# A change to a kernel

A Trainium2 kernel in raw Bass. Each change is traced through the code before it is run; then its result is given, and at the end why.

## The inputs

From the reference program:

~~~python
kernel_name = 'mk_adj_ffn_d2_adj_r2_071bc0'
~~~

The reference program's inputs, by name, type and shape:

~~~text
x: float32 [128, 128, 128]
adj: float32 [128, 128]
L0_gnn_w1_loop: float32 [128, 128]
L0_gnn_w1_neigh: float32 [128, 128]
L0_gnn_b1: float32 [128]
L0_gnn_w2_loop: float32 [128, 128]
L0_gnn_w2_neigh: float32 [128, 128]
L0_gnn_b2: float32 [128]
L0_ffn_U_i: float32 [128, 128]
L0_ffn_V_i: float32 [128, 128]
L0_ffn_b_i: float32 [128]
L0_ffn_U_f: float32 [128, 128]
L0_ffn_V_f: float32 [128, 128]
L0_ffn_b_f: float32 [128]
L0_ffn_U_c: float32 [128, 128]
L0_ffn_V_c: float32 [128, 128]
L0_ffn_b_c: float32 [128]
L0_ffn_U_o: float32 [128, 128]
L0_ffn_V_o: float32 [128, 128]
L0_ffn_b_o: float32 [128]
L1_gnn_Wc: float32 [128, 128]
L1_gnn_bc: float32 [128]
L1_gnn_g1: float32 [128]
L1_gnn_be1: float32 [128]
L1_gnn_Wq: float32 [128, 128]
L1_gnn_Wk: float32 [128, 128]
L1_gnn_Wv: float32 [128, 128]
L1_gnn_Wo: float32 [128, 128]
L1_gnn_bo: float32 [128]
L1_gnn_g2: float32 [128]
L1_gnn_be2: float32 [128]
L1_gnn_W1: float32 [128, 256]
L1_gnn_b1: float32 [256]
L1_gnn_W2: float32 [256, 128]
L1_gnn_b2: float32 [128]
L1_gnn_g3: float32 [128]
L1_gnn_be3: float32 [128]
L1_ffn_Wr: float32 [128, 8]
L1_ffn_W1s: float32 [128, 512]
L1_ffn_b1s: float32 [512]
L1_ffn_W2s: float32 [512, 128]
L1_ffn_b2s: float32 [128]
L1_ffn_W1p: float32 [8, 128, 512]
L1_ffn_b1p: float32 [8, 512]
L1_ffn_W2p: float32 [8, 512, 128]
L1_ffn_b2p: float32 [8, 128]
~~~

## The kernel

This version passes the check below. Parts that the changes do not touch are left out, as marked.

~~~python
from contextlib import ExitStack
import concourse.bass as bass
from concourse import mybir
P = 128
G = 2
GROUP = G * P
BANK = 512
LANES = 4
SLOTS = 2
PAIR = LANES // SLOTS * G
HEADS = 4
HD = P // HEADS
EXPERTS = 8
# ... lines 14 to 17 left out
TILE = 512
SUB = TILE // P
TOKENS = P * P
# ... lines 21 to 27 stand in the diff
BF16 = mybir.dt.bfloat16
U32 = mybir.dt.uint32
I32 = mybir.dt.int32
ALU = mybir.AluOpType
ACT = mybir.ActivationFunctionType
AX = mybir.AxisListType
def build(nc, t):
    B, N, D = t["x"].shape
    assert B == N == D == P
    J = B // (G * LANES)
    ctx = ExitStack()
    with ctx:
        def sb(name, shape, dt=F32):
            return ctx.enter_context(nc.sbuf_tensor(name, shape, dt))
        sems = {}
        def sem(name, *which):
            key = "_".join([name, *map(str, which)])
            if key not in sems:
                sems[key] = ctx.enter_context(nc.semaphore(key))
            return sems[key]
        psum = ctx.enter_context(nc.psum_tensor("psum", [P, 8, BANK], F32))
# ... lines 49 to 90 left out
        def rises(step, s):
            return sem(PLACE[step][0], s)
        def at(step, s, n):
            name, per_pass, k = PLACE[step]
            return sem(name, s), nth(n, per_pass, k) + (1 if name in AHEAD else 0)
        def bank(s, k):
            return psum[:, 4 * s + k, :]
# ... lines 98 to 101 left out
        def lane(s, k, n=1):
            at_col = (s * 16 + k) * GROUP
            return room[:, at_col:at_col + n * GROUP]
# ... lines 105 to 114 left out
        states = sb("states", [P, N + 1, B])
# ... lines 116 to 127 left out
        gate_v = sb("gate_v", [P, 3, P])
        w2_gnn = sb("w2_gnn", [P, 2, P])
        up_w = sb("up_w", [P, 1 + EXPERTS, FF])
        down_w = sb("down_w", [P, 1 + EXPERTS, FC, P])
# ... lines 132 to 138 stand in the diff
        def row(name):
            return row_b[:, ROWS.index("L1_gnn_" + name), :].unsqueeze(1).to_broadcast([P, G, P])
        adj = sb("adj", [P, P])
        adj_t = sb("adj_t", [P, P])
        lap_t = sb("lap_t", [P, P])
        ident = sb("ident", [P, P])
        ident_h = sb("ident_h", [P, P], BF16)
        ones = sb("ones", [P, P])
        mask_add = sb("mask_add", [P, HEADS, P], BF16)
        row_any = sb("row_any", [P, P])
        sc = sb("sc", [P, 16])
        expert_no = sb("expert_no", [P, PAIR, EXPERTS])
        head_col = sb("head_col", [P, HEADS])
        half_neg = sb("half_neg", [P, G])
# ... lines 153 to 160 stand in the diff
        rstd = sb("rstd", [P, 2 * LANES, G])
        top = sb("top", [P, LANES, 2, G * HEADS])
        inv_sum = sb("inv_sum", [P, LANES, G, HEADS])
# ... lines 164 to 168 left out
        token_no = sb("token_no", [P, B], I32)
        before = sb("before", [P, P], BF16)
# ... lines 171 to 187 left out
        def _(sp):
            sp.dma_start(adj[:], t["adj"]).then_inc(sem("adj_loaded"), 16)
            for name in ("L0_gnn_w1_loop", "L0_gnn_w1_neigh", "L0_gnn_w2_loop", "L0_gnn_w2_neigh"):
                sp.dma_start(W[name][:], t[name]).then_inc(sem("l0_loaded"), 16)
            for k, name in enumerate(("L0_gnn_b1", "L0_gnn_b2")):
                sp.dma_start(col_b[:, k:k + 1], t[name].unsqueeze(1)).then_inc(sem("l0_loaded"), 16)
# ... lines 194 to 211 left out
            for s in range(LANES):
                sp.wait_ge(sem("x1_stored", s), 16 * J + 1)
            def load_x1(s, b):
                sp.dma_start(squares(lane(s, 0)), x1_dram[:, b, :]).then_inc(sem("c_x1_in", s), 16)
            def store_y(s, b, count):
                sp.wait_ge(sem("e_y", s), count)
# ... lines 218 to 233 left out
            for s in range(SLOTS):
                sp.wait_ge(sem("scattered", s), 16 * PAIR * TOP * J)
# ... lines 236 to 242 left out
            for s in range(LANES):
                sp.wait_ge(sem("out_stored", s), 16 * J + 1)
            with sp.Fori(0, TILES // SLOTS) as j:
                (read,) = early(sp, at("m_ids", 0, j)[1])
                for s in range(SLOTS):
                    at_row = sp.value_load(tile_at[0:1, bass.ds(j * SLOTS + s, 1)], min_val=0, max_val=EXPERTS * REGION)
                    sp.wait_ge(rises("m_ids", s), read)
                    sp.dma_start(routed[:, s, :, :], routed_dram[bass.ds(at_row, TILE), :].rearrange(
                        "(a p) d -> p a d", p=P)).then_inc(sem("m_rows_in", s), 16)
        @block.gpsimd
        def _(pool):
            nc.gpsimd.memset(ident[:], 0.0).then_inc(sem("p_zero"), 1)
            nc.gpsimd.memset(ones[:], 1.0)
            nc.gpsimd.memset(ones_h[:], 1.0)
            nc.gpsimd.memset(half_neg[:], -0.5)
# ... lines 258 to 264 stand in the diff
            spots = iter(range(64))
            for name, count in AHEAD.items():
# ... lines 267 to 272 stand in the diff
                           allow_small_or_imprecise_dtypes=True)
            nc.gpsimd.iota(next_row[:], pattern=[[REGION, EXPERTS]], base=0, channel_multiplier=0,
                           allow_small_or_imprecise_dtypes=True).then_inc(sem("d_counted"), 1)
            pool.wait_ge(sem("p_zero"), 2)
            nc.gpsimd.affine_select(out=head_col[:], in_=ones[:, 0:HEADS], compare_op=ALU.is_gt, fill=0.0, base=1,
                                    pattern=[[-HD, HEADS]], channel_multiplier=1)
            nc.gpsimd.iota(padding[:, :, ROW - 1].bitcast(I32), pattern=[[P, SUB]], base=TOKENS, channel_multiplier=1)
            nc.gpsimd.affine_select(out=before[:], in_=ones_h[:], compare_op=ALU.is_gt, fill=0.0, base=0,
                                    pattern=[[1, P]], channel_multiplier=-1)
            nc.gpsimd.affine_select(out=ident[:], in_=ident[:], compare_op=ALU.not_equal, fill=1.0, base=0,
                                    pattern=[[-1, P]], channel_multiplier=1).then_inc(sem("ident"), 1)
            pool.wait_ge(sem("ident"), 1)
            nc.gpsimd.affine_select(out=head_col[:], in_=head_col[:], compare_op=ALU.is_gt, fill=0.0, base=HD,
                                    pattern=[[HD, HEADS]], channel_multiplier=-1)
            nc.gpsimd.tensor_copy(ident_h[:], ident[:]).then_inc(sem("consts"), 1)
            def inverse_deviation(tag, s, n):
                pool.wait_ge(*at(tag + "_moments", s, n))
                k = of_norm(tag, s)
                nc.gpsimd.tensor_tensor(rstd[:, k, :], moments[:, k, :, 1], eps_tile[:], ALU.add).then_inc(rises(tag + "_var", s), 1)
                pool.wait_ge(*at(tag + "_var", s, n))
                nc.gpsimd.tensor_tensor(rstd[:, k, :], rstd[:, k, :], half_neg[:], ALU.pow).then_inc(rises(tag + "_rstd", s), 1)
            def vector_sum(tag, s, n, ready, out, a, b):
                pool.wait_ge(*ready)
                nc.gpsimd.tensor_tensor(squares(out), squares(a), b, ALU.add).then_inc(rises(tag, s), 1)
            def carry_wait_pool(k):
                return nc.gpsimd.tensor_tensor(starts[:, k:k + 1], ones[:, 0:1], ones[:, 0:1], ALU.mult)
            for s in range(LANES):
                inverse_deviation("a1", s, 1)
            with pool.Fori(0, J - 1) as j:
                for s in range(LANES):
                    inverse_deviation("a1", s, j + 2)
                for s in range(LANES):
# ... lines 305 to 310 stand in the diff
            pool.dma_start(up_w[:, 0, :], t["L1_ffn_W1s"]).then_inc(sem("l1_loaded"), 16)
            pool.dma_start(up_w[:, 1:, :], t["L1_ffn_W1p"].rearrange("e p f -> p e f")).then_inc(sem("l1_loaded"), 16)
# ... lines 313 to 315 left out
            with nc.allow_non_contiguous_dma(reason="small bias columns"):
                pool.dma_start(up_b[:, 0, :], t["L1_ffn_b1s"].rearrange("(c p) -> p c", p=P)).then_inc(sem("l1_loaded"), 16)
                pool.dma_start(up_b[:, 1:, :], t["L1_ffn_b1p"].rearrange("e (c p) -> p e c", p=P)).then_inc(sem("l1_loaded"), 16)
                for k in range(2):
                    pool.dma_start(col_b[:, 5 + k:6 + k], t["L1_gnn_b1"][k * P:(k + 1) * P].unsqueeze(1)).then_inc(sem("l1_loaded"), 16)
            pool.dma_start(down_b[0:EXPERTS, :], t["L1_ffn_b2p"]).then_inc(sem("l1_loaded"), 16)
# ... lines 322 to 327 stand in the diff
                nc.gpsimd.tensor_copy(squares(lane(s, 6)),
                                      states[:, 1:, bass.ds(b0, G)].rearrange("p n b -> p b n")).then_inc(sem("c_hs", s), 1)
            def scatter(pair, b):
                for k in range(TOP):
                    pool.indirect_dma_start(
                        routed_dram, bass.IndirectOffsetOnAxis(ap=row_idx[:, pair, b, k:k + 1], axis=0),
                        routed[:, pair, b, :], None).then_inc(sem("scattered", pair), 16)
            def both_halves(first, n1, second, n2, shared, n3, more):
# ... lines 336 to 376 left out
            for s in range(LANES):
                pool.wait_ge(sem("e_y", s), J)
                pool.wait_ge(sem("out_stored", s), 16 * J + 1)
# ... lines 380 to 384 left out
            with pool.Fori(0, TILES // SLOTS) as j:
                for s in range(SLOTS):
                    pool.wait_ge(sem("m_y", s), j + 2)
                    carry_wait_pool(60 + s)
                    for a in range(SUB):
                        pool.indirect_dma_start(
                            t["out"], bass.IndirectOffsetOnAxis(ap=row_token[:, s, a:a + 1], axis=0),
                            squares(tile(s, 11))[:, a, :], None, compute_op=ALU.add).then_inc(sem("m_added", s), 16)
# ... lines 393 to 395 left out
        def _(dve):
            V = nc.vector
            def carry_wait():
                V.tensor_copy(waiting[:], ones[:, 0:1])
# ... lines 400 to 415 left out
            def gain(tag, s, n, src, vector):
                dve.wait_ge(*at(tag + "_moments", s, n))
                for b in range(G):
                    last = V.scalar_tensor_tensor(src[:, b, :], src[:, b, :], moments[:, s, b, 0:1], row(vector)[:, 0, :],
                                                  ALU.subtract, ALU.mult)
                last.then_inc(rises(tag + "_gained", s), 1)
            def shift(tag, s, n, src, dst, added, done):
                dve.wait_ge(*at(tag + "_gained", s, n))
                dve.wait_ge(*at(tag + "_rstd", s, n))
                for b in range(G):
                    last = V.scalar_tensor_tensor(dst[:, b, :], src[:, b, :], rstd[:, s, b:b + 1], added[:, b, :],
                                                  ALU.mult, ALU.add)
                last.then_inc(rises(done, s), 1)
            dve.wait_ge(sem("adj_t_psum"), 1)
# ... lines 430 to 435 stand in the diff
                    measure("a1", s, n, squares(lane(s, 14)))
            def normalize_x(n):
                for s in range(LANES):
                    normalize("a1", s, n, squares(lane(s, 14)), squares(lane(s, 1)))
            def convolutions(n, more):
# ... lines 441 to 443 left out
                for s in range(LANES):
                    dve.wait_ge(*at("a1_normed", s, n))
                    dve.wait_ge(sem("x1_stored", s), 16 * n - 15)
                    V.scalar_tensor_tensor(lane(s, 0), lane(s, 1), 0.5, lane(s, 14), ALU.mult, ALU.add).then_inc(rises("a_x_half", s), 1)
# ... lines 448 to 453 left out
                for s in range(LANES):
                    dve.wait_ge(*at("a_h2_psum", s, n))
                    dve.wait_ge(*at("a_x_half", s, n))
                    V.tensor_tensor(lane(s, 0), lane(s, 0), lane_bank(s, 1), ALU.add).then_inc(rises("a_x1", s), 1)
# ... lines 458 to 463 left out
            with dve.Fori(0, J - 1) as j:
                convolutions(j + 1, True)
            convolutions(J, False)
            dve.wait_ge(sem("gates_loaded"), 16 * 9)
# ... lines 468 to 548 stand in the diff
                one, two, three = pairs_of(first), pairs_of(second), pairs_of(shared)
                for s in one:
                    dve.wait_ge(sem("c_x1_in", s), 16 * n1)
                    dve.wait_ge(*at("c_hs_psum", s, n1))
                    V.scalar_tensor_tensor(lane(s, 0), lane_bank(s, 0), 0.5, lane(s, 0), ALU.mult, ALU.add).then_inc(rises("c_x2", s), 1)
                    dve.wait_ge(*at("c_x2", s, n1))
                    measure("c1", s, n1, squares(lane(s, 0)))
                for s in two:
                    dve.wait_ge(*at("c_wo_psum", s, n2))
                    dve.wait_ge(*at("c_x1_bo", s, n2))
                    V.tensor_tensor(lane(s, 5), lane_bank(s, 1), lane(s, 3), ALU.add).then_inc(rises("c_res2", s), 1)
# ... lines 560 to 565 left out
                for s in three:
                    dve.wait_ge(*at("e_down_psum", s, n3))
                    V.tensor_tensor(lane(s, 11), lane(s, 11), lane_bank(s, 1), ALU.add).then_inc(sem("e_y", s), 1)
                for s in two:
                    shift("c3", s, n2, squares(lane(s, 5)), squares(lane(s, 5)), row("be2"), "c_x2n")
                for s in one:
                    dve.wait_ge(*at("c_h_psum", s, n1))
                    V.tensor_tensor(squares(lane(s, 3)), squares(lane_bank(s, 0)), row("bc"), ALU.add).then_inc(rises("c_h", s), 1)
# ... lines 574 to 577 left out
                for s in one:
                    shift("c2", s, n1, squares(lane(s, 3)), squares(lane(s, 3)), row("be1"), "c2_shifted")
                    dve.wait_ge(*at("c2_shifted", s, n1))
                    V.scalar_tensor_tensor(lane(s, 4), lane(s, 3), 0.0, lane(s, 1), ALU.max, ALU.add).then_inc(rises("c_block_x1", s), 1)
                for s in two:
                    dve.wait_ge(*at("c_ff_psum", s, n2))
                    dve.wait_ge(*at("c_x2_b2", s, n2))
                    V.tensor_tensor(lane(s, 1), lane_bank(s, 1), lane(s, 3), ALU.add).then_inc(rises("c_res3", s), 1)
                    dve.wait_ge(*at("c_res3", s, n2))
                    measure("c4", s, n2, squares(lane(s, 1)))
                for s in one:
                    dve.wait_ge(*at("c_q_psum", s, n1))
                    dve.wait_ge(*at("c_x1_bo", s, n1))
                    V.tensor_tensor(squares(lane(s, 4)), squares(lane_bank(s, 0)),
                                    row_any[:].unsqueeze(1).to_broadcast([P, G, P]), ALU.mult).then_inc(rises("c_q", s), 1)
# ... lines 593 to 605 left out
                for s in one:
# ... lines 607 to 609 left out
                    V.tensor_reduce(top[:, s, 0, :], lane_banks(s).rearrange("p b (h m) -> p (b h) m", h=HEADS), AX.X, ALU.max).then_inc(rises("c_max", s), 1)
                    dve.wait_ge(*at("c_max", s, n1))
                    V.tensor_scalar(top[:, s, 1, :], top[:, s, 0, :], -1.0, None, ALU.mult).then_inc(rises("c_negmax", s), 1)
                if second is not None:
                    route(second, n2)
                for s in one:
                    dve.wait_ge(*at("c_o_psum", s, n1))
                    V.reciprocal(inv_sum[:, s], attended(s)[:, :, :, HD]).then_inc(rises("c_inv", s), 1)
                    dve.wait_ge(*at("c_inv", s, n1))
                    V.tensor_tensor(squares(lane(s, 1)).rearrange("p b (h d) -> p b h d", h=HEADS),
                                    attended(s)[:, :, :, 0:HD], inv_sum[:, s].unsqueeze(3).to_broadcast([P, G, HEADS, HD]),
                                    ALU.mult).then_inc(rises("c_o", s), 1)
# ... lines 622 to 629 left out
            def route(s, n):
# ... lines 631 to 672 left out
                for k in range(TOP):
                    dve.wait_ge(*at(f"d_prod{k}", s, n))
                    V.tensor_reduce(R[0][:, :, 6 + k], R[10 + k], AX.X, ALU.add).then_inc(rises(f"d_slot{k}", s), 1)
# ... lines 676 to 684 left out
            dve.wait_ge(sem("d_counted"), J * SLOTS + 1)
            for s in range(LANES):
                dve.wait_ge(sem("out_stored", s), 16 * J + 1)
# ... lines 688 to 690 left out
            count, tiles_of, upto = (cells[:, 8 * k:8 * k + EXPERTS] for k in range(3))
# ... lines 692 to 720 left out
            with dve.Fori(0, TILES // SLOTS) as j:
                n = j + 1
                for s in range(SLOTS):
# ... lines 724 to 727 left out
                    V.tensor_copy(tile(s, 6), down_w[:, bass.ds(e + 1, 1), :, :].rearrange("p a c d -> p (a c d)")).then_inc(sem("m_staged", s), 1)
                    first, diff, part_w, weight = (row_weight[:, s, k, :] for k in range(4))
                    dve.wait_ge(sem("m_rows_in", s), 16 * n)
                    V.tensor_scalar(first, routed[:, s, :, P + 2], expert_no[:, 0, bass.ds(e, 1)], None, ALU.is_equal).then_inc(rises("m_is_first", s), 1)
                    V.tensor_tensor(diff, routed[:, s, :, P], routed[:, s, :, P + 1], ALU.subtract).then_inc(rises("m_diff", s), 1)
                    dve.wait_ge(*at("m_diff", s, n))
                    V.tensor_tensor(part_w, first, diff, ALU.mult).then_inc(rises("m_part", s), 1)
                    dve.wait_ge(*at("m_part", s, n))
                    V.tensor_tensor(weight, part_w, routed[:, s, :, P + 1], ALU.add).then_inc(rises("m_weight", s), 1)
# ... lines 737 to 741 left out
                for s in range(SLOTS):
                    dve.wait_ge(*at("m_down_psum", s, n))
                    V.tensor_tensor(squares(tile(s, 11)), squares(bank(s, 1)),
                                    row_weight[:, s, 3, :].unsqueeze(2).to_broadcast([P, SUB, P]), ALU.mult).then_inc(sem("m_y", s), 1)
        @block.scalar
        def _(act):
            A = nc.scalar
# ... lines 749 to 755 stand in the diff
                for s in range(LANES):
                    act.wait_ge(sem("a_x1t_psum", s), n)
                    b0 = (n * LANES - LANES + s) * G
                    A.copy(states[:, 1:, bass.ds(b0, G)].rearrange("p n b -> p b n"), squares(lane_bank(s, 2))).then_inc(sem("a_x1t", s), 1)
            def convolutions(n, follows):
                for s in range(LANES):
                    act.wait_ge(*at("a_xt_psum", s, n))
                    A.copy(lane(s, 2), lane_bank(s, 0)).then_inc(rises("a_xt", s), 1)
                if follows:
                    states_in(n - 1)
                for s in range(LANES):
                    act.wait_ge(*at("a_h1t_psum", s, n))
                    A.activation(lane(s, 4), lane_bank(s, 2), ACT.Relu, bias=col_b[:, 0:1]).then_inc(rises("a_h1t", s), 1)
                for s in range(LANES):
                    act.wait_ge(*at("a_z2_psum", s, n))
                    A.copy(lane(s, 6), lane_bank(s, 1)).then_inc(rises("a_z2", s), 1)
                for s in range(LANES):
                    act.wait_ge(*at("a_h2t_psum", s, n))
                    A.activation(lane(s, 7), lane_bank(s, 2), ACT.Relu, bias=col_b[:, 2:3], scale=0.5).then_inc(rises("a_h2t", s), 1)
            convolutions(1, False)
            with act.Fori(0, J - 1) as j:
                convolutions(j + 2, True)
            states_in(J)
            act.wait_ge(sem("gates_scaled"), 1)
            with act.Fori(0, N // 2) as pair:
# ... lines 781 to 790 stand in the diff
            def both_halves(first, n1, second, n2, shared, n3):
                pairs_of = lambda p: () if p is None else lanes_of(p)
                one, two, three = pairs_of(first), pairs_of(second), pairs_of(shared)
                def shared_up(c):
                    for s in three:
                        act.wait_ge(*at(f"e_up{c}_psum", s, n3))
                        A.activation(lane(s, 12 + c), lane_bank(s, 1), ACT.Gelu, bias=up_b[:, 0, c:c + 1]).then_inc(rises(f"e_up{c}", s), 1)
                shared_up(0)
                for s in two:
                    act.wait_ge(*at("c_ot_psum", s, n2))
                    A.copy(lane(s, 2), lane_bank(s, 0)).then_inc(rises("c_ot", s), 1)
                for c in range(1, FC):
                    shared_up(c)
                for s in one:
                    act.wait_ge(*at("c_xp_psum", s, n1))
                    A.copy(lane(s, 5), lane_bank(s, 0)).then_inc(rises("c_xp", s), 1)
                for s in two:
                    act.wait_ge(*at("c_x2t_psum", s, n2))
                    A.copy(lane(s, 2), lane_bank(s, 0)).then_inc(rises("c_x2t", s), 1)
                for k in range(2):
                    for s in two:
                        act.wait_ge(*at(f"c_up{k}_psum", s, n2))
                        A.activation(lane(s, 7 + k), lane_bank(s, 1 + k), ACT.Gelu, bias=col_b[:, 5 + k:6 + k]).then_inc(rises(f"c_up{k}", s), 1)
                for s in one:
                    act.wait_ge(*at("c_x1t_psum", s, n1))
                    A.copy(lane(s, 2), lane_bank(s, 0)).then_inc(rises("c_x1t", s), 1)
                for s in one:
# ... lines 818 to 821 left out
                    A.copy(v_ones[:, s, :, :, 0:HD].rearrange("p b h d -> p (b h) d"),
                           lane_bank(s, 3).rearrange("p (c d) -> p c d", d=HD)).then_inc(rises("c_v", s), 1)
                for s in two:
                    act.wait_ge(*at("c_x4t_psum", s, n2))
                    A.copy(lane(s, 2), lane_bank(s, 0)).then_inc(rises("c_x4t", s), 1)
                def route_exp():
                    act.wait_ge(*at("d_sub", second, n2))
                    A.activation(router[:, second, 2], router[:, second, 1], ACT.Exp).then_inc(rises("d_exp", second), 1)
                for s in one:
                    act.wait_ge(*at("c_negmax", s, n1))
                    for b in range(G):
                        for h in range(HEADS):
                            c = b * HEADS + h
                            last = A.activation(lane(s, 7, 4)[:, c * P:(c + 1) * P], lane_banks(s)[:, b, h * P:(h + 1) * P], ACT.Exp,
                                                bias=top[:, s, 1, c:c + 1])
# ... lines 837 to 841 left out
                for b in range(G):
                    for s in one:
                        act.wait_ge(*at(f"c_pt{b}_psum", s, n1))
                        A.copy(lane(s, 12 + 2 * b, 2), lane_banks(s)[:, b, :]).then_inc(rises(f"c_pt{b}", s), 1)
                if second is not None:
                    act.wait_ge(*at("d_maskt_psum", second, n2))
                    A.copy(mask_t[0:EXPERTS, second, :], bank(second, 0)[0:EXPERTS, :]).then_inc(rises("d_maskt", second), 1)
# ... lines 849 to 855 left out
            with act.Fori(0, TILES // SLOTS) as j:
                n = j + 1
                for s in range(SLOTS):
                    act.wait_ge(*at("m_xt_psum", s, n))
                    A.copy(tile(s, 2), bank(s, 0)).then_inc(rises("m_xt", s), 1)
                for s in range(SLOTS):
                    for c in range(FC):
                        act.wait_ge(*at(f"m_up{c}_psum", s, n))
                        A.activation(tile(s, 12 + c), bank(s, (1 + c) % 4), ACT.Gelu, bias=tile(s, 7)[:, c:c + 1]).then_inc(rises(f"m_h{c}", s), 1)
        @block.tensor
        def _(pe):
            T = nc.tensor
            def transposes(out, src, done, rows=P):
                for b in range(src.shape[1]):
                    last = T.transpose(squares(out)[:rows, b, :], src[:, b, :], ident[:])
                last.then_inc(done, 1)
            def by_square(out, left, right, done):
                for b in range(G):
                    last = T.matmul(squares(out)[:, b, :], left[:, b, :], right, start=(b == 0), stop=True, skip_group_check=True)
                last.then_inc(done, 1)
            pe.wait_ge(sem("adj_loaded"), 16)
# ... lines 877 to 882 stand in the diff
                    pe.wait_ge(*at("a2_normed", s, n))
                    pe.wait_ge(*at("a_xt", s, reader))
                    transposes(lane_bank(s, 2), squares(lane(s, 8)), sem("a_x1t_psum", s))
            def convolutions(n, follows):
                for s in range(LANES):
# ... lines 888 to 891 left out
                    by_square(lane_bank(s, 1), squares(lane(s, 1)), adj_t[:], rises("a_z1_psum", s))
                if follows:
                    states_out(n - 1, n)
                for s in range(LANES):
                    pe.wait_ge(*at("a_xt", s, n))
                    if follows:
                        pe.wait_ge(sem("a_x1t", s), n - 1)
                    T.matmul(lane_bank(s, 2), W["L0_gnn_w1_loop"][:], lane(s, 2), start=True, stop=False)
                    pe.wait_ge(*at("a_z1", s, n))
                    T.matmul(lane_bank(s, 2), W["L0_gnn_w1_neigh"][:], lane(s, 3), start=False, stop=True).then_inc(rises("a_h1t_psum", s), 1)
# ... lines 902 to 904 left out
                for s in range(LANES):
                    pe.wait_ge(*at("a_h1", s, n))
                    by_square(lane_bank(s, 1), squares(lane(s, 5)), adj_t[:], rises("a_z2_psum", s))
                for s in range(LANES):
                    T.matmul(lane_bank(s, 2), W["L0_gnn_w2_loop"][:], lane(s, 4), start=True, stop=False)
                    pe.wait_ge(*at("a_z2", s, n))
                    T.matmul(lane_bank(s, 2), W["L0_gnn_w2_neigh"][:], lane(s, 6), start=False, stop=True).then_inc(rises("a_h2t_psum", s), 1)
# ... lines 912 to 915 left out
            with pe.Fori(0, J - 1) as j:
                convolutions(j + 2, True)
# ... lines 918 to 962 stand in the diff
            pe.wait_ge(sem("recurrence_done"), 1)
            def both_halves(first, n1, second, n2, shared, n3):
                pairs_of = lambda p: () if p is None else lanes_of(p)
                one, two, three = pairs_of(first), pairs_of(second), pairs_of(shared)
                def shared_up(c):
                    for s in three:
# ... lines 969 to 973 left out
                        T.matmul(lane_bank(s, 1), up_w[:, 0, c * P:(c + 1) * P], lane(s, 2), start=True, stop=True).then_inc(rises(f"e_up{c}_psum", s), 1)
# ... lines 975 to 1009 left out
                for s in two:
                    pe.wait_ge(*at("c_x2t", s, n2))
                    for k in range(2):
                        T.matmul(lane_bank(s, 1 + k), W["L1_gnn_W1"][:, k * P:(k + 1) * P], lane(s, 2), start=True, stop=True).then_inc(rises(f"c_up{k}_psum", s), 1)
# ... lines 1014 to 1024 left out
                for s in one:
                    pe.wait_ge(*at("c_x1t", s, n1))
                    T.matmul(lane_bank(s, 0), W["L1_gnn_Wq"][:], lane(s, 2), start=True, stop=True).then_inc(rises("c_q_psum", s), 1)
# ... lines 1028 to 1086 left out
            with pe.Fori(0, TILES // SLOTS) as j:
# ... lines 1088 to 1097 left out
                for s in range(SLOTS):
                    for a in range(SUB):
                        for c in range(FC):
                            if a == 0:
                                pe.wait_ge(*at(f"m_h{c}", s, n))
                            last = T.matmul(squares(bank(s, 1))[:, a, :], squares(tile(s, 12 + c))[:, a, :],
                                            tile(s, 6)[:, c * P:(c + 1) * P], start=(a == 0 and c == 0), stop=(c == FC - 1),
                                            skip_group_check=True)
# ... lines 1106 to 1128 left out
~~~

## The check

Each version is built for the chip and then run in the instruction-level simulator with its race detector on. The run must end, and the outputs must be finite and agree with the reference within bounds. A version can fail by a data race, a semaphore race, a deadlock, NaN or inf, wrong values, a read of memory that it has not written, or a refusal by the build. The simulator fills memory that was never written with NaN and refuses most reads of bytes that still belong to an earlier tile. The race detector takes semaphore waits and drains, with what follows from them, as order. Queue order serves between TensorE's matmuls and transposes, except in the row-tile case below; on another engine it does not order a compute instruction's write after an earlier compute instruction's read, whatever the distance. It also counts as data races, when nothing orders them, two engines on one PSUM bank and 32-partition quadrant, reads included; two matmuls from different row tiles of one tiling mode into one bank and quadrant; and two Pool instructions in which different Q7 cores both read or both write the same 16 partitions, the cores being counted from each operand's start partition. A wait on an engine's compute instruction covers its earlier compute instructions. Most reads of SBUF or PSUM bytes last written under another tensor's name are refused, padding included.

## Change 1, to the kernel above

~~~diff
--- before.py
+++ after.py
@@ -21,7 +21,8 @@
 REGION = TOKENS + TILE
 TILES = (TOP * TOKENS + EXPERTS * (TILE - 1)) // TILE
 TILES += TILES % 2
-SQUARINGS = 28
+STEPS = 4
+SQUARINGS = P // STEPS - 1
 EPS = 1e-5
 L1_LOADS = 16 * (7 + 1 + 1 + 1 + 1 + EXPERTS + 2 + 2 + 2 + 9)
 F32 = mybir.dt.float32
@@ -132,7 +133,7 @@
         up_b = sb("up_b", [P, 1 + EXPERTS, FC])
         down_b = sb("down_b", [EXPERTS + 1, P])
         col_b = sb("col_b", [P, 8])
-        gate_b = sb("gate_b", [P, 3])
+        gate_b = sb("gate_b", [1, 3, P])
         ROWS = ("L1_gnn_bc", "L1_gnn_g1", "L1_gnn_be1", "L1_gnn_bo", "L1_gnn_g2", "L1_gnn_be2",
                 "L1_gnn_b2", "L1_gnn_g3", "L1_gnn_be3")
         row_b = sb("row_b", [P, len(ROWS), P])
@@ -153,8 +154,9 @@
         eps_tile = sb("eps_tile", [P, G])
         starts = sb("starts", [P, 64])
         waiting = sb("waiting", [P, 1])
-        sym, power, tmp, tmp2 = (lane(1, 9, 2)[:, k * P:(k + 1) * P] for k in range(4))
+        sym, power, tmp, square = (lane(1, 9, 2)[:, k * P:(k + 1) * P] for k in range(4))
         cell, state_cell, in_cand, cell_tanh = (lane(0, 9, 2)[:, k * B:(k + 1) * B] for k in range(4))
+        hidden = lane(2, 9, 2).rearrange("p (k b) -> p k b", k=STEPS)
         gates = lane(0, 11, 3)[:, 0:6 * B].rearrange("p (k g b) -> p k g b", k=2, g=3)
         stats = sb("stats", [P, 2 * LANES, G, 6])
         moments = sb("moments", [P, 2 * LANES, G, 2])
@@ -258,7 +260,6 @@
             nc.gpsimd.memset(eps_tile[:], EPS)
             nc.gpsimd.memset(mask_t[:], 1.0)
             nc.gpsimd.memset(states[:, 0, :], 0.0)
-            nc.gpsimd.memset(cell[:], 0.0)
             nc.gpsimd.memset(v_ones[:], 1.0)
             nc.gpsimd.iota(expert_no[:], pattern=[[0, PAIR], [1, EXPERTS]], base=0, channel_multiplier=0,
                            allow_small_or_imprecise_dtypes=True)
@@ -267,6 +268,7 @@
                 for s in range(count):
                     spot = next(spots)
                     nc.gpsimd.memset(starts[:, spot:spot + 1], 0.0).then_inc(sem(name, s), 1)
+            nc.gpsimd.memset(starts[:, 60:61], 0.0).then_inc(sem("r_kept"), 1)
             nc.gpsimd.memset(padding[:], 0.0).then_inc(sem("p_zero"), 1)
             nc.gpsimd.iota(token_no[:], pattern=[[P, B]], base=0, channel_multiplier=1)
             nc.gpsimd.iota(region_at[:], pattern=[[REGION, EXPERTS]], base=0, channel_multiplier=0,
@@ -305,6 +307,10 @@
                     inverse_deviation("a2", s, j + 1)
             for s in range(LANES):
                 inverse_deviation("a2", s, J)
+            for s in range(LANES):
+                pool.wait_ge(sem("a_x1t", s), J)
+            nc.gpsimd.memset(cell[:], 0.0).then_inc(sem("r_zero"), 1)
+            nc.gpsimd.memset(hidden[:, STEPS - 1, :], 0.0).then_inc(sem("r_zero"), 1)
             for name in ("L1_gnn_Wc", "L1_gnn_Wq", "L1_gnn_Wk", "L1_gnn_Wv", "L1_gnn_Wo", "L1_gnn_W1", "L1_ffn_Wr"):
                 pool.dma_start(W[name][:], t[name]).then_inc(sem("l1_loaded"), 16)
             pool.dma_start(w2_gnn[:], t["L1_gnn_W2"].rearrange("(c p) d -> p c d", p=P)).then_inc(sem("l1_loaded"), 16)
@@ -322,6 +328,13 @@
             pool.dma_start(down_b[EXPERTS:EXPERTS + 1, :], t["L1_ffn_b2s"].unsqueeze(0)).then_inc(sem("l1_loaded"), 16)
             for k, name in enumerate(ROWS):
                 pool.dma_start(row_b[:, k, :], t[name].partition_broadcast(P)).then_inc(sem("l1_loaded"), 16)
+            with pool.Fori(0, N // STEPS) as quad:
+                for step in range(STEPS):
+                    k, n = step % 2, quad * 2 + step // 2 + 1
+                    pool.wait_ge(*at("r_state", k, n))
+                    nc.gpsimd.tensor_copy(states[:, bass.ds(quad * STEPS + step + 1, 1), :].rearrange("p a b -> p (a b)"),
+                                          hidden[:, step, :]).then_inc(sem("r_kept"), 1)
+            pool.wait_ge(sem("r_kept"), N + 1)
             pool.wait_ge(sem("l1_loaded"), L1_LOADS)
             pool.wait_ge(sem("recurrence_done"), 1)
             def hidden_columns(s, b0):
@@ -430,6 +443,37 @@
             V.tensor_copy(adj_t[:], bank(0, 0)[:, 0:P]).then_inc(sem("adj_t"), 1)
             dve.wait_ge(sem("l0_loaded"), 16 * 6)
             V.tensor_scalar(col_b[:, 2:3], col_b[:, 1:2], 0.5, None, ALU.mult).then_inc(sem("b2_half"), 1)
+            V.tensor_tensor(tmp[:], adj[:], adj_t[:], ALU.add).then_inc(sem("one_shot"), 1)
+            dve.wait_ge(sem("one_shot"), 1)
+            V.tensor_scalar(sym[:], tmp[:], 0.5, None, ALU.mult).then_inc(sem("one_shot"), 1)
+            dve.wait_ge(sem("one_shot"), 2)
+            V.tensor_reduce(sc[:, 0:1], sym[:], AX.X, ALU.add, apply_absolute_value=True).then_inc(sem("one_shot"), 1)
+            dve.wait_ge(sem("one_shot"), 3)
+            V.tensor_scalar(square[:], ones[:], sc[:, 0:1], None, ALU.mult).then_inc(sem("e_spread"), 1)
+            dve.wait_ge(sem("e_bound_psum"), 1)
+            V.tensor_reduce(sc[:, 1:2], bank(1, 2)[:, 0:P], AX.X, ALU.max).then_inc(sem("one_shot"), 1)
+            dve.wait_ge(sem("one_shot"), 4)
+            V.tensor_scalar(sc[:, 5:6], sc[:, 1:2], 1e-30, None, ALU.add).then_inc(sem("one_shot"), 1)
+            dve.wait_ge(sem("one_shot"), 5)
+            V.scalar_tensor_tensor(square[:], ident[:], sc[:, 5:6], sym[:], ALU.mult, ALU.add).then_inc(sem("e_copied"), 1)
+            def trace_of_square(count):
+                dve.wait_ge(sem("e_copied"), count)
+                V.tensor_tensor_reduce(tmp[:], square[:], ident[:], 1.0, 0.0, ALU.mult, ALU.add, sc[:, 2:3]).then_inc(sem("e_diag"), 1)
+            def inverse_trace(count):
+                dve.wait_ge(sem("e_trace_psum"), count)
+                V.reciprocal(sc[:, 3:4], bank(1, 3)[:, 0:1]).then_inc(sem("e_inv"), 1)
+            trace_of_square(1)
+            inverse_trace(1)
+            V.tensor_scalar(tmp[:], adj[:], 0.0, None, ALU.is_gt).then_inc(sem("one_shot"), 1)
+            dve.wait_ge(sem("one_shot"), 6)
+            V.tensor_reduce(sc[:, 10:11], tmp[:], AX.X, ALU.max).then_inc(sem("one_shot"), 1)
+            dve.wait_ge(sem("one_shot"), 7)
+            V.tensor_scalar(tmp[:], tmp[:], sc[:, 10:11], 1e9, ALU.subtract, ALU.mult).then_inc(sem("one_shot"), 1)
+            V.tensor_scalar(power[:], ident[:], sc[:, 10:11], None, ALU.mult).then_inc(sem("m_diag"), 1)
+            dve.wait_ge(sem("one_shot"), 8)
+            V.tensor_copy(mask_add[:], tmp[:].unsqueeze(1).to_broadcast([P, HEADS, P])).then_inc(sem("mask"), 1)
+            dve.wait_ge(sem("m_any_psum"), 1)
+            V.tensor_scalar(row_any[:], bank(1, 2)[:, 0:P], HD ** -0.5, None, ALU.mult).then_inc(sem("row_any"), 1)
             def measure_x(n):
                 for s in range(LANES):
                     dve.wait_ge(sem("x_in", s), 16 * n)
@@ -468,81 +512,47 @@
             for k in (0, 2):
                 V.tensor_scalar(gate_u[:, k, :], gate_u[:, k, :], 0.5, None, ALU.mult)
                 V.tensor_scalar(gate_v[:, k, :], gate_v[:, k, :], 0.25, None, ALU.mult)
-                V.tensor_scalar(gate_b[:, k:k + 1], gate_b[:, k:k + 1], 0.5, None, ALU.mult)
+                V.tensor_scalar(gate_b[:, k, :], gate_b[:, k, :], 0.5, None, ALU.mult)
             V.tensor_scalar(gate_v[:, 1, :], gate_v[:, 1, :], 0.5, None, ALU.mult).then_inc(sem("gates_scaled"), 1)
-            V.tensor_tensor(tmp[:], adj[:], adj_t[:], ALU.add).then_inc(sem("one_shot"), 1)
-            dve.wait_ge(sem("one_shot"), 1)
-            V.tensor_scalar(sym[:], tmp[:], 0.5, None, ALU.mult).then_inc(sem("one_shot"), 1)
-            dve.wait_ge(sem("one_shot"), 2)
-            V.tensor_reduce(sc[:, 0:1], sym[:], AX.X, ALU.add, apply_absolute_value=True).then_inc(sem("one_shot"), 1)
-            dve.wait_ge(sem("one_shot"), 3)
-            V.tensor_scalar(tmp2[:], ones[:], sc[:, 0:1], None, ALU.mult).then_inc(sem("e_spread"), 1)
-            dve.wait_ge(sem("e_bound_psum"), 1)
-            V.tensor_reduce(sc[:, 1:2], bank(0, 0)[:, 0:P], AX.X, ALU.max).then_inc(sem("one_shot"), 1)
-            dve.wait_ge(sem("one_shot"), 4)
-            V.scalar_tensor_tensor(power[:], ident[:], sc[:, 1:2], sym[:], ALU.mult, ALU.add).then_inc(sem("e_power"), 1)
-            def trace_of(ap, count):
-                V.tensor_tensor_reduce(tmp[:], ap, ident[:], 1.0, 0.0, ALU.mult, ALU.add, sc[:, 2:3]).then_inc(sem("e_diag"), 1)
-            dve.wait_ge(sem("e_power"), 1)
-            trace_of(power[:], 1)
-            dve.wait_ge(sem("e_trace_psum"), 1)
-            V.reciprocal(sc[:, 3:4], bank(0, 1)[:, 0:1]).then_inc(sem("e_inv"), 1)
-            dve.wait_ge(sem("e_inv"), 1)
-            V.tensor_scalar(power[:], power[:], sc[:, 3:4], None, ALU.mult).then_inc(sem("e_power"), 1)
-            with dve.Fori(0, SQUARINGS) as q:
-                dve.wait_ge(sem("e_square_psum"), q + 1)
-                dve.wait_ge(sem("e_power"), q + 2)
-                V.tensor_copy(tmp2[:], bank(0, 0)[:, 0:P]).then_inc(sem("e_copied"), 1)
-                dve.wait_ge(sem("e_copied"), q + 1)
-                trace_of(tmp2[:], q + 2)
-                dve.wait_ge(sem("e_trace_psum"), q + 2)
-                V.reciprocal(sc[:, 3:4], bank(0, 1)[:, 0:1]).then_inc(sem("e_inv"), 1)
-                dve.wait_ge(sem("e_inv"), q + 2)
-                V.tensor_scalar(power[:], tmp2[:], sc[:, 3:4], None, ALU.mult).then_inc(sem("e_power"), 1)
-            dve.wait_ge(sem("e_power"), SQUARINGS + 2)
-            trace_of(power[:], SQUARINGS + 2)
-            dve.wait_ge(sem("e_diag"), SQUARINGS + 2)
-            V.tensor_tensor_reduce(tmp[:], power[:], sym[:], 1.0, 0.0, ALU.mult, ALU.add, sc[:, 4:5]).then_inc(sem("e_rayleigh"), 1)
-            dve.wait_ge(sem("e_trace_psum"), SQUARINGS + 2)
-            V.tensor_copy(sc[:, 5:7], bank(0, 1)[:, 0:2]).then_inc(sem("one_shot"), 1)
-            dve.wait_ge(sem("one_shot"), 5)
-            V.reciprocal(sc[:, 7:8], sc[:, 5:6]).then_inc(sem("e_inv"), 1)
-            dve.wait_ge(sem("e_inv"), SQUARINGS + 2)
-            V.tensor_scalar(sc[:, 8:9], sc[:, 6:7], sc[:, 7:8], 1e-8, ALU.mult, ALU.add).then_inc(sem("one_shot"), 1)
-            dve.wait_ge(sem("one_shot"), 6)
-            V.reciprocal(sc[:, 9:10], sc[:, 8:9]).then_inc(sem("e_inv"), 1)
-            dve.wait_ge(sem("e_inv"), SQUARINGS + 3)
-            V.tensor_scalar(tmp2[:], adj_t[:], sc[:, 9:10], 2.0, ALU.mult, ALU.mult).then_inc(sem("one_shot"), 1)
-            dve.wait_ge(sem("one_shot"), 7)
-            V.tensor_tensor(lap_t[:], tmp2[:], ident[:], ALU.subtract).then_inc(sem("lap_t"), 1)
-            V.tensor_scalar(tmp[:], adj[:], 0.0, None, ALU.is_gt).then_inc(sem("one_shot"), 1)
-            dve.wait_ge(sem("one_shot"), 8)
-            V.tensor_reduce(sc[:, 10:11], tmp[:], AX.X, ALU.max).then_inc(sem("one_shot"), 1)
-            dve.wait_ge(sem("one_shot"), 9)
-            V.tensor_scalar(tmp[:], tmp[:], sc[:, 10:11], 1e9, ALU.subtract, ALU.mult).then_inc(sem("one_shot"), 1)
-            V.tensor_scalar(power[:], ident[:], sc[:, 10:11], None, ALU.mult).then_inc(sem("m_diag"), 1)
-            dve.wait_ge(sem("one_shot"), 10)
-            V.tensor_copy(mask_add[:], tmp[:].unsqueeze(1).to_broadcast([P, HEADS, P])).then_inc(sem("mask"), 1)
-            dve.wait_ge(sem("m_any_psum"), 1)
-            V.tensor_scalar(row_any[:], bank(0, 0)[:, 0:P], HD ** -0.5, None, ALU.mult).then_inc(sem("row_any"), 1)
-            dve.wait_ge(sem("row_any"), 1)
-            def recur(pair, n, k):
-                now = pair * 2 + k
-                V.scalar_tensor_tensor(state_cell[:], states[:, now, :], 0.5, cell[:], ALU.mult, ALU.mult).then_inc(rises("r_hc", k), 1)
+            def recur(quad, step, meanwhile):
+                k, n = step % 2, quad * 2 + step // 2 + 1
+                V.scalar_tensor_tensor(state_cell[:], hidden[:, (step - 1) % STEPS, :], 0.5, cell[:], ALU.mult, ALU.mult).then_inc(rises("r_hc", k), 1)
                 dve.wait_ge(*at("r_gates", k, n))
                 V.scalar_tensor_tensor(in_cand[:], gates[:, k, 0, :], 1.0, gates[:, k, 1, :], ALU.add, ALU.mult).then_inc(rises("r_ic", k), 1)
                 dve.wait_ge(*at("r_ic", k, n))
-                dve.wait_ge(*at("r_hc", k, n))
                 V.tensor_tensor(cell[:], state_cell[:], in_cand[:], ALU.add).then_inc(rises("r_cell", k), 1)
-                dve.wait_ge(*at("r_cell", k, n))
+                meanwhile()
                 dve.wait_ge(*at("r_tanh", k, n))
-                V.scalar_tensor_tensor(states[:, now + 1, :], gates[:, k, 2, :], 1.0, cell_tanh[:], ALU.add, ALU.mult).then_inc(rises("r_state", k), 1)
+                V.scalar_tensor_tensor(hidden[:, step, :], gates[:, k, 2, :], 1.0, cell_tanh[:], ALU.add, ALU.mult).then_inc(rises("r_state", k), 1)
                 dve.wait_ge(*at("r_state", k, n))
-            with dve.Fori(0, N // 2) as pair:
-                for k in range(2):
-                    recur(pair, pair + 1, k)
-            dve.wait_ge(*at("r_state", 1, N // 2))
+            dve.wait_ge(sem("r_zero"), 2)
+            def four_steps(quad, squares_too):
+                def normed_power():
+                    dve.wait_ge(sem("e_inv"), quad + 1)
+                    V.tensor_scalar(power[:], square[:], sc[:, 3:4], None, ALU.mult).then_inc(sem("e_power"), 1)
+                def copied_square():
+                    dve.wait_ge(sem("e_square_psum"), quad + 1)
+                    V.tensor_copy(square[:], bank(1, 2)[:, 0:P]).then_inc(sem("e_copied"), 1)
+                for step, meanwhile in enumerate((normed_power, copied_square, lambda: trace_of_square(quad + 2),
+                                                  lambda: inverse_trace(quad + 2))):
+                    if step == 0:
+                        dve.wait_ge(sem("r_kept"), quad * STEPS + 1)
+                    recur(quad, step, meanwhile if squares_too else lambda: None)
+            with dve.Fori(0, N // STEPS - 1) as quad:
+                four_steps(quad, True)
+            four_steps(N // STEPS - 1, False)
             V.tensor_copy(sc[:, 12:13], ones[:, 0:1]).then_inc(sem("recurrence_done"), 1)
+            V.tensor_tensor_reduce(tmp[:], square[:], sym[:], 1.0, 0.0, ALU.mult, ALU.add, sc[:, 4:5]).then_inc(sem("e_rayleigh"), 1)
+            dve.wait_ge(sem("e_rayleigh_psum"), 1)
+            V.tensor_copy(sc[:, 6:7], bank(1, 3)[:, 1:2]).then_inc(sem("one_shot"), 1)
+            dve.wait_ge(sem("one_shot"), 9)
+            V.tensor_scalar(sc[:, 8:9], sc[:, 6:7], sc[:, 3:4], 1e-8, ALU.mult, ALU.add).then_inc(sem("one_shot"), 1)
+            dve.wait_ge(sem("one_shot"), 10)
+            V.reciprocal(sc[:, 9:10], sc[:, 8:9]).then_inc(sem("one_shot"), 1)
+            dve.wait_ge(sem("one_shot"), 11)
+            V.tensor_scalar(square[:], adj_t[:], sc[:, 9:10], 2.0, ALU.mult, ALU.mult).then_inc(sem("one_shot"), 1)
+            dve.wait_ge(sem("one_shot"), 12)
+            V.tensor_tensor(lap_t[:], square[:], ident[:], ALU.subtract).then_inc(sem("lap_t"), 1)
             dve.wait_ge(sem("l1_loaded"), L1_LOADS)
             def both_halves(first, n1, second, n2, shared, n3):
                 pairs_of = lambda p: () if p is None else lanes_of(p)
@@ -749,7 +759,7 @@
             for k, name in enumerate("ico"):
                 act.dma_start(gate_u[:, k, :], t["L0_ffn_U_" + name]).then_inc(sem("gates_loaded"), 16)
                 act.dma_start(gate_v[:, k, :], t["L0_ffn_V_" + name]).then_inc(sem("gates_loaded"), 16)
-                act.dma_start(gate_b[:, k:k + 1], t["L0_ffn_b_" + name].unsqueeze(1)).then_inc(sem("gates_loaded"), 16)
+                act.dma_start(gate_b[:, k, :], t["L0_ffn_b_" + name].unsqueeze(0)).then_inc(sem("gates_loaded"), 16)
             act.wait_ge(sem("l0_loaded"), 16 * 6)
             act.wait_ge(sem("b2_half"), 1)
             def states_in(n):
@@ -781,10 +791,9 @@
                 for k in range(2):
                     n = pair + 1
                     act.wait_ge(*at("r_zic_psum", k, n))
-                    A.activation(gates[:, k, 0, :], psum[:, 2 * k, 0:B], ACT.Tanh, bias=gate_b[:, 0:1])
-                    A.activation(gates[:, k, 1, :], psum[:, 2 * k, B:2 * B], ACT.Tanh, bias=gate_b[:, 1:2]).then_inc(rises("r_gates", k), 1)
+                    A.activation(gates[:, k, 0:2, :].rearrange("p g b -> p (g b)"), psum[:, 2 * k, 0:2 * B], ACT.Tanh).then_inc(rises("r_gates", k), 1)
                     act.wait_ge(*at("r_zo_psum", k, n))
-                    A.activation(gates[:, k, 2, :], psum[:, 2 * k + 1, 0:B], ACT.Tanh, bias=gate_b[:, 2:3]).then_inc(rises("r_out_gate", k), 1)
+                    A.activation(gates[:, k, 2, :], psum[:, 2 * k + 1, 0:B], ACT.Tanh).then_inc(rises("r_out_gate", k), 1)
                     act.wait_ge(*at("r_cell", k, n))
                     A.activation(cell_tanh[:], cell[:], ACT.Tanh, scale=0.5).then_inc(rises("r_tanh", k), 1)
             act.wait_ge(sem("l1_loaded"), L1_LOADS)
@@ -877,6 +886,13 @@
             pe.wait_ge(sem("consts"), 1)
             T.transpose(bank(0, 0)[:, 0:P], adj[:], ident[:]).then_inc(sem("adj_t_psum"), 1)
             pe.wait_ge(sem("adj_t"), 1)
+            pe.wait_ge(sem("e_spread"), 1)
+            T.transpose(bank(1, 2)[:, 0:P], square[:], ident[:]).then_inc(sem("e_bound_psum"), 1)
+            pe.wait_ge(sem("e_diag"), 1)
+            T.matmul(bank(1, 3)[:, 0:1], ones[:], sc[:, 2:3], start=True, stop=True).then_inc(sem("e_trace_psum"), 1)
+            pe.wait_ge(sem("m_diag"), 1)
+            T.matmul(bank(1, 2)[:, 0:P], ones[:], power[:], start=True, stop=True).then_inc(sem("m_any_psum"), 1)
+            pe.wait_ge(sem("row_any"), 1)
             pe.wait_ge(sem("l0_loaded"), 16 * 6)
             def states_out(n, reader):
                 for s in range(LANES):
@@ -918,45 +934,42 @@
             states_out(J, J)
             for s in range(LANES):
                 pe.wait_ge(sem("a_x1t", s), J)
-            pe.wait_ge(sem("e_spread"), 1)
-            T.transpose(bank(0, 0)[:, 0:P], tmp2[:], ident[:]).then_inc(sem("e_bound_psum"), 1)
-            pe.wait_ge(sem("e_diag"), 1)
-            T.matmul(bank(0, 1)[:, 0:1], ones[:], sc[:, 2:3], start=True, stop=True).then_inc(sem("e_trace_psum"), 1)
-            with pe.Fori(0, SQUARINGS) as q:
-                pe.wait_ge(sem("e_power"), q + 2)
-                T.matmul(bank(0, 0)[:, 0:P], power[:], power[:], start=True, stop=True).then_inc(sem("e_square_psum"), 1)
-                pe.wait_ge(sem("e_diag"), q + 2)
-                T.matmul(bank(0, 1)[:, 0:1], ones[:], sc[:, 2:3], start=True, stop=True).then_inc(sem("e_trace_psum"), 1)
-            pe.wait_ge(sem("e_rayleigh"), 1)
-            T.matmul(bank(0, 1)[:, 0:1], ones[:], sc[:, 2:3], start=True, stop=True)
-            T.matmul(bank(0, 1)[:, 1:2], ones[:], sc[:, 4:5], start=True, stop=True).then_inc(sem("e_trace_psum"), 1)
-            pe.wait_ge(sem("m_diag"), 1)
-            T.matmul(bank(0, 0)[:, 0:P], ones[:], power[:], start=True, stop=True).then_inc(sem("m_any_psum"), 1)
-            pe.wait_ge(sem("row_any"), 1)
             pe.wait_ge(sem("gates_scaled"), 1)
             def gate_bank(k, g):
                 return psum[:, 2 * k + (g == 2), (g % 2) * B:(g % 2 + 1) * B]
             def input_part(now, k):
                 for g in range(3):
                     T.matmul(gate_bank(k, g), gate_u[:, g, :], states[:, now, :], start=(g != 1), stop=False, skip_group_check=True)
-            def state_part(now, k):
+                    T.matmul(gate_bank(k, g), gate_b[:, g, :], ones[0:1, :], start=False, stop=False, skip_group_check=True)
+            def state_part(step, k):
                 for g in range(3):
-                    last = T.matmul(gate_bank(k, g), gate_v[:, g, :], states[:, now, :], start=False, stop=True, skip_group_check=True)
+                    last = T.matmul(gate_bank(k, g), gate_v[:, g, :], hidden[:, step, :], start=False, stop=True, skip_group_check=True)
                     if g == 1:
                         last.then_inc(rises("r_zic_psum", k), 1)
                 last.then_inc(rises("r_zo_psum", k), 1)
+            def after_step(quad, step, more=True):
+                k = step % 2
+                pe.wait_ge(*at("r_state", k, quad * 2 + step // 2 + 1))
+                state_part(step, 1 - k)
+                if more:
+                    input_part(quad * STEPS + step + 3, k)
             input_part(1, 0)
-            state_part(0, 0)
+            pe.wait_ge(sem("r_zero"), 2)
+            state_part(STEPS - 1, 0)
             input_part(2, 1)
-            with pe.Fori(0, N // 2 - 1) as pair:
-                pe.wait_ge(*at("r_state", 0, pair + 1))
-                state_part(pair * 2 + 1, 1)
-                input_part(pair * 2 + 3, 0)
-                pe.wait_ge(*at("r_state", 1, pair + 1))
-                state_part(pair * 2 + 2, 0)
-                input_part(pair * 2 + 4, 1)
-            pe.wait_ge(*at("r_state", 0, N // 2))
-            state_part(N - 1, 1)
+            with pe.Fori(0, N // STEPS - 1) as quad:
+                after_step(quad, 0)
+                pe.wait_ge(sem("e_power"), quad + 1)
+                T.matmul(bank(1, 2)[:, 0:P], power[:], power[:], start=True, stop=True).then_inc(sem("e_square_psum"), 1)
+                after_step(quad, 1)
+                after_step(quad, 2)
+                pe.wait_ge(sem("e_diag"), quad + 2)
+                T.matmul(bank(1, 3)[:, 0:1], ones[:], sc[:, 2:3], start=True, stop=True).then_inc(sem("e_trace_psum"), 1)
+                after_step(quad, 3)
+            for step in range(3):
+                after_step(N // STEPS - 1, step, more=step < 2)
+            pe.wait_ge(sem("e_rayleigh"), 1)
+            T.matmul(bank(1, 3)[:, 1:2], ones[:], sc[:, 4:5], start=True, stop=True).then_inc(sem("e_rayleigh_psum"), 1)
             pe.wait_ge(sem("l1_loaded"), L1_LOADS)
             pe.wait_ge(sem("lap_t"), 1)
             pe.wait_ge(sem("mask"), 1)
~~~

### Trace

1. Hunks in order.
   - STEPS=4, SQUARINGS=31.
   - `gate_b` becomes [1,3,P].
   - `tmp2` becomes `square`; `hidden` is a view of lane(2,9,2).
   - The `cell` memset moves later, under `r_zero`; `r_kept` gets a start increment from a memset of starts[:,60].
   - Pool gains a copy loop from `hidden` to `states`.
   - The DVE eigenvalue start and mask work move ahead of the convolutions, on banks (1,2) and (1,3).
   - The DVE recurrence is interleaved with the squarings.
   - ACT loads gate_b as rows and drops the biases.
   - PE gains the early matmuls, one-partition bias matmuls and the `after_step` schedule.

2. Indices of the recurrence. For step T=4q+step, k=T%2 and n=2q+step//2+1=T//2+1. ACT's loop uses n=pair+1 with T=2·pair+k, so the counts agree: T=0 gives (0,1), T=63 gives (1,32), T=127 gives (1,64). PE runs `input_part(1,0)`, `state_part(3,0)`, `input_part(2,1)`. After T it then does the state part of T+1 and `input_part(T+3)`, for T+2. The loop's last trip q=30 ends at input 126; the tail gives 127, 128 and no more. The indices hold.

3. Bias matmuls in PSUM. For each k, g=0 starts bank 2k and clears its bits, then the bias adds. g=1 with `start=False` finds clear bits at columns 128 to 255 and overwrites, then its bias adds. g=2 starts bank 2k+1. That is the first idiom the Trainium skill's PSUM page gives for two groups in one bank. `gate_b[:, g, :]` and `ones[0:1, :]` both sit on partition 0, so there is one row position. The scaled rows are ordered by `gates_scaled`, incremented after them. Sound.

4. `hidden` reuse. T=0 reads hidden[3] and cell after `r_zero` reaches 2. Pool copies hidden[step] after `r_state`. DVE overwrites slots of quad q only after `r_kept >= 4q+1`; the start increment gives 1 and each quad gives 4, so q=1 waits for 5, q=31 for 125, and pool's final wait is 129. PE's read of hidden[step] ends before the gates of T+1, so the write at T+4 follows it. Pool overwrites states[T+1] after `r_state` of T, which follows PE's input read through zic, gates and tanh. No race and no cycle.

5. Removed waits in `recur`. The `r_hc` wait is gone, but `r_ic` follows it on DVE and is waited for. The `r_cell` wait is gone, but `r_tanh` comes from ACT after its `r_cell` wait. `state_cell` and `in_cand` are rewritten after the `r_state` wait. Closed by those lines.

6. Squaring counts. `e_copied` is 1 early, then q+2. `e_diag`, `e_trace_psum` and `e_inv` are each 1, then q+2. `e_power` and `e_square_psum` are q+1. In q=0, step 0 waits for `e_inv` 1 and raises `e_power` 1; PE waits for that after `after_step(0,0)`; step 1 waits for `e_square_psum` 1; the trace goes through `e_diag` 2 and `e_trace_psum` 2. At q=30 the values are 31 and 32. `square` is read in step 0 and rewritten in step 1 past an `r_state` wait. Banks 6 and 7 are apart from gate banks 0 to 3. No wait lacks its increment.

7. Tail. `one_shot` stood at 8; it goes 9, 10, 11, 12, each waited for. The quotient is sum(square·sym) times 1/trace(square), from the last `sc[:, 3:4]`, covered by later `r_state` waits. `recurrence_done` rises before this tail, while sym and square still occupy lane(1,9,2). Could a later stage write there? One printed writer, ACT's Exp into `lane(s, 7, 4)`, waits for `c_negmax` from DVE after the tail, and PE waits for `lap_t`. Pool's `c_hs` goes to lane 6. Clear on the printed lines.

8. Early PE part. Bank (1,2) gets the transpose, is read by DVE, then gets the m_any matmul after `m_diag`; PE waits for `row_any` before the convolutions. `ones`, `ident` and `adj` reach DVE through `adj_t_psum`, since PE had waited for `consts` and `adj_loaded`. Whether left-out convolution lines use lane(1,9) or lane(1,10) is not printed.

9. First operands of the moved DVE block. In order, the queue holds `V.tensor_copy(adj_t[:], bank(0, 0)[:, 0:P]).then_inc(sem("adj_t"), 1)`, then `dve.wait_ge(sem("l0_loaded"), 16 * 6)`, then the `col_b` scaling with `b2_half`, then `V.tensor_tensor(tmp[:], adj[:], adj_t[:], ALU.add)`. Which wait orders the read of `adj_t` after its write? `l0_loaded` comes from SP's DMAs of weights and biases, which depend on nothing of DVE's. `b2_half` is waited for by ACT, not by DVE here. `adj_t` is waited for by PE only. The next DVE wait, `one_shot` 1, stands after the read.

10. Does the removed position supply what is missing? The old block ran after all convolutions, where DVE had waited on its own later increments, such as `a1_normed` or `a_x_half`; those covered the adj_t copy. The new place has no such wait. The Trainium skill's VectorE page says the DRAIN does not make a same-engine read-after-write safe. It also measures one intervening DVE op as removing the stale read, and the col_b op does intervene. The values may therefore be right on silicon, but the check takes only waits and drains as order on this engine. The write and read of `adj_t` cover the same 128×128 words.

11. Neighbours in that block. sym waits for tmp (1), the reduction for sym (2), spread for sc0 (3), sc5 for sc1 (4), and square for sc5 (5). `tmp` is rewritten after `e_trace_psum`, which follows `e_diag`. The mask copy waits for 8. Every other dependent pair has its wait; only adj_t lacks one.

12. Weighing. The schedule, counts, PSUM bits and recurrence values come out right. The one unclosed access is the early read of `adj_t`, unordered on every schedule and met near the start of the DVE stream. Some doubt remains over whether the detector counts the intervening operation as enough. The forecast is a data race on `adj_t`.

Verdict before the run: it fails with a data race (chance of passing: 27 in 100).

### Result

The version failed with a data race.

~~~text
RaceCondition: Single-core race (core 0)
READ(adj_t) without proper synchronization with prior op WRITE(adj_t) which is DVE instruction #1, but this READ is only synchronized with DVE instructions through #0.
Prior Instruction I-1359 : DVE TensorCopy wait:S[adj_t_psum]>=1 out=[dt.float32@adj_t_set:[[128, 128], [1, 128]]] in=[dt.float32@psum_set:[[4096, 128], [1, 128]]]  update:S[adj_t]++1
Current Instruction I-1362 : DVE TensorTensor out=[dt.float32@room_set+6656:[[16384, 128], [1, 128]]] in=[dt.float32@adj_set:[[128, 128], [1, 128]], dt.float32@adj_t_set:[[128, 128], [1, 128]]] op=AluOpType.add  update:S[one_shot]++1
~~~

## Trying a fix

Step 9 found it. The message's WRITE is `V.tensor_copy(adj_t[:], ...)`, DVE instruction #1, raising `adj_t`; its READ is the moved `V.tensor_tensor(tmp[:], adj[:], adj_t[:], ALU.add)`, which raises `one_shot` and is synchronized only through #0. Step 11 finds no other such pair.

~~~diff
--- before.py
+++ after.py
@@ -444,4 +444,5 @@
             dve.wait_ge(sem("l0_loaded"), 16 * 6)
             V.tensor_scalar(col_b[:, 2:3], col_b[:, 1:2], 0.5, None, ALU.mult).then_inc(sem("b2_half"), 1)
+            dve.wait_ge(sem("adj_t"), 1)
             V.tensor_tensor(tmp[:], adj[:], adj_t[:], ALU.add).then_inc(sem("one_shot"), 1)
             dve.wait_ge(sem("one_shot"), 1)
~~~

The wait for `adj_t` 1 orders the read after the copy that raises it. The copy stands earlier in the DVE stream, so no cycle arises, and no count changes. The first fault stopped the run early, so the recurrence, the one-partition bias matmuls and the use of lanes 9 and 10 in left-out convolution lines remain untested. The counts traced in steps 4 to 7 hold, which favours a pass. Chance of passing: 82 in 100.

The patched version passed the check.

The pass confirms that the wait for `adj_t` 1 closes the race and that the check finds no second fault behind it; the patched version was not run on a chip. The patch cures the fault. It asks for no order beyond what the add needs for its data, and gives up no part of the change. The printed code shows no other place to mend.

## Why change 1 failed

The deciding rule comes from the check: on DVE only waits and drains, with what follows from them, give order, and a wait on a compute instruction covers the engine's earlier compute instructions. Before the change the add stood after the convolutions, where a DVE wait such as the one for `a_x_half`, on DVE's own later increment, covered the copy.

For a chip the case is unclear. The measurements that step 10 takes from the Trainium skill's VectorE page were of other operations, and this pair was not run on a chip.

The trace in hindsight. The forecast of a data race on `adj_t` was right. Steps 9 and 10 decided it and hold: one found no DVE wait on the copy, the other what had protected the old position.

Recounted: `r_kept` reaches 4q+1 before quad q, so 125 at q=31, and 129 at the end; `one_shot` stands at 8 before the tail and ends at 12; the last looped input index is 126.

The failing run settles step 12's doubt: the detector does not accept the intervening operation as order. Steps 7 and 8 left open what the left-out lines do with lane(1,9,2). The failing run stopped too early to tell, but the patched version kept that layout and the new recurrence, and passed.

To carry over. When a block of DVE work is moved earlier, list for each operand that the block reads, whichever engine wrote it, the wait that ordered that write at the old place, and check that the new place still has a wait or a drain that does so before the first read.
